# A change to a kernel

A Trainium2 kernel in raw Bass. Each change is traced through the code before it is run; then its result is given, and at the end why.

## The inputs

The reference program's inputs, by name, type and shape:

~~~text
x: float32 [32, 64, 128]
ctx_1024: float32 [32, 64, 128]
mask_1x1xSxS2_fk1: float32 [1, 1, 64, 64]
L0_attn_W_in: float32 [128, 2320]
L0_attn_conv_w: float32 [256, 4]
L0_attn_conv_b: float32 [256]
L0_attn_delta_param: float32 [16]
L0_attn_W_gate: float32 [128, 256]
L0_attn_norm_w: float32 [256]
L0_attn_W_out: float32 [256, 128]
L0_xattn_Wq: float32 [128, 128]
L0_xattn_bq: float32 [128]
L0_xattn_Wk: float32 [128, 128]
L0_xattn_bk: float32 [128]
L0_xattn_Wv: float32 [128, 128]
L0_xattn_bv: float32 [128]
L0_xattn_Wo: float32 [128, 128]
L0_xattn_bo: float32 [128]
L0_ffn_w_gate: float32 [16, 128]
L0_ffn_w1_e: float32 [16, 64, 128]
L0_ffn_w3_e: float32 [16, 64, 128]
L0_ffn_w2_e: float32 [16, 128, 64]
L0_ffn_w1_s: float32 [128, 128]
L0_ffn_w3_s: float32 [128, 128]
L0_ffn_w2_s: float32 [128, 128]
L1_attn_w_qkv: float32 [128, 384]
L1_attn_w_out: float32 [128, 128]
L1_attn_b_out: float32 [128]
L1_xattn_Wq: float32 [128, 128]
L1_xattn_Wkv: float32 [128, 256]
L1_xattn_Wout: float32 [128, 128]
L1_xattn_bout: float32 [128]
L1_ffn_proj_w: float32 [8, 128]
L1_ffn_proj_b: float32 [8]
L1_ffn_expert_bias: float32 [8]
L1_ffn_fc1_w: float32 [8, 256, 128]
L1_ffn_fc1_b: float32 [8, 256]
L1_ffn_fc2_w: float32 [8, 128, 256]
L1_ffn_fc2_b: float32 [8, 128]
L1_ffn_sh1_w: float32 [512, 128]
L1_ffn_sh1_b: float32 [512]
L1_ffn_sh2_w: float32 [128, 512]
L1_ffn_sh2_b: float32 [128]
~~~

## The kernel

This version passes the check below. Parts that the changes do not touch are left out, as marked.

~~~python
from contextlib import ExitStack
import concourse.bass as bass
from concourse import mybir
F32 = mybir.dt.float32
BF16 = mybir.dt.bfloat16
I32 = mybir.dt.int32
ALU = mybir.AluOpType
ACT = mybir.ActivationFunctionType
AX = mybir.AxisListType.X
P = 128
SEQ = 64
TOKENS = 2048
CHUNK = 512
NCH = TOKENS // CHUNK
TILES = CHUNK // P
SEQS = CHUNK // SEQ
# ... lines 17 to 23 left out
def _program(nc, ctx, dram, out, where_c, where_w):
# ... lines 25 to 28 left out
    bank = [ctx.enter_context(nc.psum_tensor(f"bank{k}", [P, 512], F32)) for k in range(8)]
# ... lines 30 to 33 left out
    w_sb = [sb(f"w{n}", [P, sum(k for _, k in w.values()) - (0 if n else skip0)]) for n, w in enumerate(where_w)]
# ... lines 35 to 37 left out
    def const_bf(name):
        return const(name).bitcast(BF16)
# ... lines 40 to 55 left out
    s_resid = sem("resid_ready")
# ... lines 57 to 63 left out
    def wait(eng, s, value):
        if isinstance(value, int) and value <= 0:
            return
        eng.wait_ge(s, value + 1 if any(s is one_ahead for one_ahead in (s_x, s_lnv, s_cen, s_t1, s_zt)) else value)
# ... lines 68 to 74 left out
    def norm_pe_centre(pe, t):
        wait(pe, s_resid, t + 1)
# ... lines 77 to 80 left out
    def norm_act_square(act, t, centred=None):
        if centred is None:
            wait(act, s_resid, t + 1)
# ... lines 84 to 106 left out
    def is_last(c):
        return isinstance(c, int) and c == NCH - 1
    def run(eng, fronts, pres, tails, opening):
        hook = nothing
# ... lines 111 to 127 left out
    def fold_mean(n):
        at = sum(t[3] for t in to_centre[:n])
        return wmean[:, at:at + to_centre[n][3]]
# ... lines 131 to 136 left out
    def carve(start):
        at = [start]
        def take(n):
            at[0] += n
            assert at[0] <= 24624, at[0]
            return arena[:, at[0] - n:at[0]]
        return take
    ident_bf = const_bf("ident_bf")
# ... lines 145 to 192 left out
    s_zt = sem("logits_stored")
# ... lines 194 to 233 left out
    sel16v = const_bf("sel16").rearrange("p (i n) -> p i n", i=8)
# ... lines 235 to 256 left out
                                      sem("windows_projected"))
    in_ab = const_sb[:, where_c["in_a"][0]:where_c["in_a"][0] + 2 * P].rearrange("p (w n) -> p w n", w=2)
    s_hs_read, s_wl, s_wb = sem("head_sums_read"), sem("window_log_sum"), sem("window_bounds")
    take = carve(6700)
    probT4 = [take(4 * CHUNK).rearrange("p (g b j q) -> p g b j q", g=4, b=2, j=4) for _ in range(2)]
    attn4 = [take(CHUNK), sb("attn4_odd", [P, CHUNK])[:]]
    maxT4 = [take(SEQ).bitcast(BF16) for _ in range(2)]
    take = carve(11840)
    q4 = take(CHUNK)
    qx4 = take(4 * CHUNK).rearrange("p (b j q) -> p b j q", b=SEQS, j=4)
    k4 = [ap.rearrange("p (b t) -> p b t", b=4) for ap in (take(4 * P), sb("k4_second", [P, 4 * P])[:], sb("k4_third", [P, 4 * P])[:])]
    kx4 = take(SEQS * 4 * P).rearrange("p (b j t) -> p b j t", b=SEQS, j=4)
    vx4_all = take(SEQS * 4 * P)
    vx4 = vx4_all.rearrange("p (b j g r) -> p b j g r", b=SEQS, j=4, g=4)
    xcat = take(2 * CHUNK).rearrange("p (b i t) -> p b i t", b=SEQS, i=2)
    max4_all = take(2 * SEQ)
    max4 = max4_all.bitcast(BF16).rearrange("p (i g r) -> p i g r", i=2, g=4)
    rden4 = rms_l[:, 0:P]
# ... lines 275 to 282 stand in the diff
    s_s4, s_mx4, s_mb4, s_tm4, s_mt4 = (sem("scores4"), sem("row_max4"), sem("row_max4_split"),
                                               sem("row_max4_turned"), sem("row_max4_copied"))
    s_t4, s_e4 = sem("scores4_by_key"), sem("exps4")
    s_pv4, s_rd4, s_o4, s_po4 = sem("pv4_ready"), sem("sum_inverse4"), sem("attn4_out"), sem("attn4_projected")
# ... lines 287 to 297 stand in the diff
        return slice(4 * (h % 2), 4 * (h % 2) + 4)
    zt = rms_l[:, P:2 * P].rearrange("p (k e) -> p k e", e=8)
    s_lg5 = sem("router5_logits")
    E5, CAP = 8, -(-(-(-TOKENS * 2 // 8) * 5) // 4)
    GELU_SET = 10
    take = carve(0)
    shared_x = take(TOKENS)
    act5 = [take(CHUNK) for _ in range(4)]
    combT5 = take(TOKENS // 2).bitcast(BF16)
    take = carve(6700)
    def small5(n, dt=F32):
        return take(n) if dt == F32 else take(-(-n // 2)).bitcast(BF16)
    def tiles5():
        return small5(P).rearrange("p (k e) -> p k e", e=E5)
    kw5, sg5, wt5, tmp5 = tiles5(), tiles5(), tiles5(), tiles5()
    eq5, ra5, rb5 = (small5(16 * 12).rearrange("p (k e) -> p k e", e=12) for _ in range(3))
    m85 = tiles5()
    tm5, ti5, tn5 = small5(16), small5(16), small5(16)
# ... lines 316 to 324 left out
    ones_bf, earlier_bf = const_bf("ones"), const_bf("earlier")
    sel8v = const_bf("sel8").rearrange("p (e n) -> p e n", e=E5)
# ... lines 327 to 373 left out
    def _(pool):
        def centre_weights():
            for n, (stage, name, first, many) in enumerate(to_centre):
# ... lines 377 to 380 left out
                pool.tensor_tensor(v, v, m.unsqueeze(2).to_broadcast([P, many, P]), ALU.add).then_inc(s_fold, 1)
# ... lines 382 to 386 left out
        def front0(c, hook, nxt):
            if not is_first(c):
                hook(0)
            for k in range(TILES):
# ... lines 391 to 393 left out
                pool.tensor_tensor(decay[k % 2], a.unsqueeze(2).to_broadcast([P, NH, SEQ]),
                                   const("upto").unsqueeze(1).to_broadcast([P, NH, SEQ]), ALU.mult).then_inc(s_R, 1)
# ... lines 396 to 415 left out
        def pre3(c, piece):
            if piece == 4:
# ... lines 418 to 420 left out
                pool.tensor_tensor(win, win, winv3.unsqueeze(2).to_broadcast([P, 2, 4, P]), ALU.mult).then_inc(s_wn, 1)
# ... lines 422 to 439 left out
        def stage4():
            pool.wait_ge(s_const, 16)
            for h in range(HALVES):
                wait(pool, s_qc4, h + 1)
                wait(pool, s_t4, 4 * (2 * h - 2))
                q = half_tokens(q4, h % 2).rearrange("p (b q) -> p b q", b=4)
                for j in range(4):
                    pool.tensor_tensor(qx4[:, half_rows(h), j, :], q,
                                       const("inner")[:, j:j + 1].unsqueeze(2).to_broadcast([P, 4, SEQ]), ALU.mult).then_inc(s_qx4, 1)
# ... lines 449 to 452 left out
    def _(act):
# ... lines 454 to 468 left out
        def front0(c, hook, nxt):
# ... lines 470 to 502 left out
            for m in range(2):
                wait(act, s_tr, 2 * c + m + 1)
                wait(act, s_y, 4 * c)
                for b in range(2):
                    r = slice(64 * b, 64 * b + 64)
# ... lines 508 to 530 left out
        def pre1(c, piece):
# ... lines 532 to 537 left out
            if piece == 1:
                wait(act, s_pv, 4 * c)
                for q, bk in enumerate((5, 0)):
                    wait(act, s_vp, 2 * c + q + 1)
                    for h2 in range(2):
                        for i in range(2):
                            r, o = slice(64 * h2, 64 * h2 + 64), 16 * i + 8 * h2
# ... lines 545 to 583 left out
        def tail1(c, part):
            if part == 1:
                norm_act_square(act, NCH + c)
            if part == 2:
                norm_act_rstd(act, NCH + c, load=is_last(c))
# ... lines 589 to 627 left out
        def pre3(c, piece):
            if piece == 0:
                for n, dst in enumerate((lq, lk[:, :, 2:2 + SEQ])):
# ... lines 631 to 639 left out
            if piece == 2:
                for n, (a, b) in enumerate(((0, 4), (4, 6))):
# ... lines 642 to 675 left out
            if part == 1:
                norm_act_square(act, 3 * NCH + c)
            if part == 2:
                norm_act_rstd(act, 3 * NCH + c, load=False)
        def k_copy4(h):
            wait(act, s_k4, h + 1)
            wait(act, s_t4, 4 * (2 * h - 4))
            act.activation(k4[h % 3], bank[4][:].rearrange("p (b t) -> p b t", b=4), ACT.Copy).then_inc(s_kx4, 1)
        def k_by_head4(h):
            wait(act, s_kx4, 5 * h + 1)
            wait(act, s_s4, 2 * (2 * h - 2))
            for j in range(4):
                act.activation(kx4[:, half_rows(h), j, :], k4[h % 3], ACT.Copy, scale=const("inner")[:, j:j + 1])\
                   .then_inc(s_kx4, 1)
        def v_by_head4(h):
            wait(act, s_v4, h + 1)
            wait(act, s_pv4, 2 * h - 2)
            for j in range(4):
# ... lines 694 to 702 stand in the diff
            wait(act, s_tm4, k + 1)
            wait(act, s_t4, 4 * k - 4)
            act.activation(maxT4[k % 2], turned4, ACT.Copy).then_inc(s_mt4, 1)
        def opening4(piece):
            if piece == 3:
                k_copy4(0)
                k_by_head4(0)
        def stage4(hook):
            act.wait_ge(s_z4, 2)
# ... lines 712 to 731 stand in the diff
        def tail4(c, part):
            if part == 1:
                norm_act_square(act, 4 * NCH + c)
            if part == 2:
                norm_act_rstd(act, 4 * NCH + c, load=False)
        def shared5(c, hook):
            if c == 0:
                for part in range(4):
                    hook(part)
                load_set(act, GELU_SET)
            for n in range(4):
                wait(act, s_sf1, 4 * c + n + 1)
                wait(act, s_sf2, 4 * c + n - 3)
                act.activation(act5[n], bank[n][:], ACT.Gelu, bias=w(5, "sb1")[:, n:n + 1]).then_inc(s_sge, 1)
                if c == 0 and n == 0:
                    wait(act, s_zt, NCH)
                    act.wait_ge(s_pv4, 4 * NCH)
                    act.wait_ge(s_t4, 16 * NCH)
# ... lines 750 to 775 left out
        def stage5(hook):
            for c in range(NCH):
                shared5(c, hook)
            for q in range(AHEAD_EXPERTS):
                for half in range(2):
                    gelu_ahead5(2 * q + half)
# ... lines 782 to 798 left out
    def _(dve):
        def setup_dve():
# ... lines 801 to 803 left out
            for n, ahead in enumerate((s_x, s_lnv, s_cen, s_t1, s_zt)):
# ... lines 805 to 817 left out
            dve.tensor_tensor(dtz[:], dt, w(0, "delta").unsqueeze(1).to_broadcast([P, NH, NH]), ALU.add).then_inc(s_dtc, 1)
# ... lines 819 to 824 left out
        def front0(c, hook, nxt):
# ... lines 826 to 858 left out
            for u in range(8):
                k, half = u // 2, u % 2
# ... lines 861 to 863 left out
                dve.tensor_tensor(Ms[k % 2][:, 8 * half:8 * half + 8, :],
                                  bank[4 + half][:].rearrange("p (h t) -> p h t", h=8), Ls[half], ALU.mult)\
# ... lines 866 to 872 left out
            if is_first(c):
# ... lines 874 to 876 left out
                for n, b in enumerate((w(3, "bo"), w(4, "bo"), w(5, "sb2"))):
# ... lines 878 to 882 left out
        def tail0(c, part):
            if part == 0:
# ... lines 885 to 890 left out
                dve.tensor_tensor(resid[:], resid[:], cols(c), ALU.add).then_inc(s_resid, 1)
            if part == 1:
                norm_dve_scale(dve, c, c, bank[6][:])
        def pre1(c, piece):
            if piece == 0:
# ... lines 896 to 898 left out
                dve.tensor_copy(cdup, ctx_c.rearrange("p (b t) -> p b t", b=SEQS).unsqueeze(2)
                                .to_broadcast([P, SEQS, 2, SEQ])).then_inc(s_cd, 1)
# ... lines 901 to 906 left out
        def front1(c, hook, nxt):
            if is_first(c):
# ... lines 909 to 911 left out
                dve.tensor_tensor(qb[:], const("group"), w(1, "bq").to_broadcast([P, 4]), ALU.mult).then_inc(s_p1, 1)
                dve.tensor_tensor(kb[:], const("inner"), w(1, "bk").to_broadcast([P, 4]), ALU.mult).then_inc(s_p1, 1)
# ... lines 914 to 919 left out
            def masked(u):
                wait(dve, s_s, 8 * c + u + 1)
                wait(dve, s_tp, 8 * c + u - 2)
                dve.tensor_tensor(prob[u % 3].rearrange("p (h t) -> p h t", h=8),
                                  bank[2 + u % 3][:].rearrange("p (h t) -> p h t", h=8),
                                  mneg[:].unsqueeze(1).to_broadcast([P, 8, SEQ]), ALU.add).then_inc(s_ms, 1)
# ... lines 926 to 928 left out
            def less_max(u):
                wait(dve, s_mx, 8 * c + u + 1)
                s = prob[u % 3].rearrange("p (h t) -> p h t", h=8)
                dve.tensor_tensor(s, s, rowmax[u % 3][:].unsqueeze(2).to_broadcast([P, 8, SEQ]), ALU.subtract).then_inc(s_sb, 1)
# ... lines 933 to 954 left out
        def tail1(c, part):
            t = NCH + c
            if part == 0:
# ... lines 958 to 960 left out
                dve.scalar_tensor_tensor(out=resid[:], in0=bank[7][:], scalar=bcen[:, 0:1], in1=cols(c), op0=ALU.add,
                                         op1=ALU.add).then_inc(s_resid, 1)
            if part == 1:
                norm_dve_scale(dve, t, c)
        def routing(c):
# ... lines 966 to 971 left out
            def b4(ap, n):
                return ap.unsqueeze(2).to_broadcast([P, ap.shape[1], n])
# ... lines 974 to 995 left out
            other = g4.unsqueeze(2).to_broadcast([P, 4, 4, 4])
            mine = g4.unsqueeze(3).to_broadcast([P, 4, 4, 4])
# ... lines 998 to 1002 left out
            step(dve.tensor_tensor(gbv, gbv, const("below4").unsqueeze(1).to_broadcast([P, 4, 16]), ALU.mult))
# ... lines 1004 to 1028 left out
            fourth = m8[:, :, 3:4].to_broadcast([P, 4, 16])
# ... lines 1030 to 1134 left out
        def tail2(c, part):
            t = 2 * NCH + c
            if part == 0:
# ... lines 1138 to 1140 left out
                dve.tensor_tensor(resid[:], bank[5][:], cols(c), ALU.add).then_inc(s_resid, 1)
            if part == 1:
                norm_dve_scale(dve, t, c)
        def pre3(c, piece):
            if piece == 0:
# ... lines 1146 to 1148 left out
                for o in range(6):
                    k = lk[:, :, o:o + 63:2].unsqueeze(3).to_broadcast([P, SEQS, SEQ // 2, 2])
                    dve.tensor_tensor(qk[:, o].rearrange("p (b m i) -> p b m i", b=SEQS, i=2), q, k, ALU.mult)\
                       .then_inc(s_qk, 1)
            if piece == 1:
                wait(dve, s_hs_read, 2 * c + 2)
                for n, a in enumerate((2, 0)):
                    dve.tensor_reduce(wmax[:, n], sco[:, a:a + 4, :].rearrange("p o n -> p n o"), AX, ALU.max).then_inc(s_wm, 1)
            if piece == 2:
                wait(dve, s_sp, 6 * c)
                for n, a in enumerate((2, 0)):
                    wait(dve, s_wm, 2 * c + n + 1)
                    dve.tensor_tensor(win[:, n], sco[:, a:a + 4, :], wmax[:, n].unsqueeze(1).to_broadcast([P, 4, P]),
# ... lines 1162 to 1166 left out
        def front3(c, hook, nxt):
# ... lines 1168 to 1176 left out
            for n in range(6):
# ... lines 1178 to 1182 left out
                v = lv[:, :, o:o + 63:2].unsqueeze(3).to_broadcast([P, SEQS, SEQ // 2, 2])
# ... lines 1184 to 1193 left out
        def tail3(c, part):
            t = 3 * NCH + c
            if part == 0:
                wait(dve, s_po3, c + 1)
                wait(dve, s_x, t)
                dve.scalar_tensor_tensor(out=resid[:].rearrange("p (k n) -> p k n", k=TILES),
                                         in0=const("windows").unsqueeze(1).to_broadcast([P, TILES, P]), scalar=bcen[:, 1:2],
                                         in1=bank[7][:].rearrange("p (k n) -> p k n", k=TILES), op0=ALU.mult, op1=ALU.add)\
                   .then_inc(s_resid, 1)
            if part == 1:
                norm_dve_scale(dve, t, c)
        def inputs4(h):
            wait(dve, s_v4, h - 1)
            wait(dve, s_x, 3 * NCH + h // 2 + 1)
            for i, src in enumerate((ctxT, xT)):
                dve.tensor_copy(xcat[:, half_rows(h), i, :], half_tokens(src, h).rearrange("p (b t) -> p b t", b=4))\
                   .then_inc(s_xc, 1)
        def q_copy4(h):
# ... lines 1212 to 1214 left out
            dve.tensor_scalar(half_tokens(q4, h % 2), projected_q4[h][:, 0:HALF], 8.0 ** -0.5, None, ALU.mult).then_inc(s_qc4, 1)
        def maxima4(k, half):
            wait(dve, s_s4, 2 * k + half + 1)
            wait(dve, s_mb4, 2 * k - 2)
            for n in range(2):
                g = 2 * half + n
                dve.tensor_reduce(rowmax4[k % 2][:, 4 * g:4 * g + 4], bank[n][:].rearrange("p (j t) -> p j t", j=4), AX,
                                  ALU.max).then_inc(s_mx4, 1)
        def split4(k):
            high, low = max4[:, k % 2, :, 0:4], max4[:, k % 2, :, 4:8]
            top = rowmax4[k % 2][:].rearrange("p (g j) -> p g j", g=4)
            if k == 0:
                dve.wait_ge(s_z4, 2)
            wait(dve, s_mx4, 4 * k + 4)
            wait(dve, s_tm4, k - 1)
            dve.tensor_copy(high, top).then_inc(s_mb4, 1)
            wait(dve, s_mb4, 2 * k + 1)
            dve.tensor_tensor(low, top, high, ALU.subtract).then_inc(s_mb4, 1)
        def divided4(k):
            wait(dve, s_pv4, k + 1)
            wait(dve, s_o4, k)
            dve.reciprocal(rden4, bank[4][:, P:2 * P]).then_inc(s_rd4, 1)
            wait(dve, s_rd4, k + 1)
            wait(dve, s_po4, k // 4 - 1)
            dve.tensor_tensor(attn4[k // 4 % 2][:, (k % 4) * P:(k % 4 + 1) * P], bank[4][:, 0:P], rden4, ALU.mult).then_inc(s_o4, 1)
        def opening4(piece):
            if piece == 0:
                inputs4(0)
            if piece == 2:
                q_copy4(0)
            if piece == 3:
                inputs4(1)
        def stage4(hook):
            for i in range(PAIRS + 2):
                if i < PAIRS:
# ... lines 1250 to 1270 stand in the diff
        def tail4(c, part):
            t = 4 * NCH + c
            if part == 0:
                wait(dve, s_po4, c + 1)
                wait(dve, s_x, t)
                settled(dve)
                dve.scalar_tensor_tensor(out=resid[:], in0=bank[7][:], scalar=bcen[:, 2:3], in1=cols(c), op0=ALU.add,
                                         op1=ALU.add).then_inc(s_resid, 1)
            if part == 1:
                wait(dve, s_rstd, t + 1)
                dve.tensor_tensor(xs[:], resid[:], rstd[:], ALU.mult).then_inc(s_xs, 1)
                norm_dve_scale(dve, t, c)
            if part == 3:
                dve.wait_ge(s_w[5], 16)
                wait(dve, s_lg5, c + 1)
                z = zt[:, TILES * c:TILES * (c + 1), :] if isinstance(c, int) else zt[:, bass.ds(c * TILES, TILES), :]
                dve.tensor_tensor(z, bank[7][:, HALF:HALF + TILES * 8].rearrange("p (k e) -> p k e", e=8),
                                  w(5, "br").unsqueeze(1).to_broadcast([P, TILES, 8]), ALU.add).then_inc(s_zt, 1)
# ... lines 1289 to 1307 left out
        def weights5():
# ... lines 1309 to 1314 left out
            def by(ap):
                return ap.unsqueeze(2).to_broadcast([P, 16, E5])
# ... lines 1317 to 1320 left out
            step(dve.tensor_tensor(sg5, sg5, w(5, "be").unsqueeze(1).to_broadcast([P, 16, E5]), ALU.add))
# ... lines 1322 to 1331 left out
            second = m85[:, :, 1:2].to_broadcast([P, 16, E5])
# ... lines 1333 to 1347 left out
        def search(it):
            done = SEARCH_OPS * it + 1
            by_e = cand.bitcast(F32).unsqueeze(1).to_broadcast([P, 16, E5])
# ... lines 1351 to 1370 left out
        def kept5():
# ... lines 1372 to 1377 left out
            thrb = thr.bitcast(F32).unsqueeze(1).to_broadcast([P, 16, E5])
# ... lines 1379 to 1394 left out
            step(dve.tensor_tensor(kw5, bank[5][:, P:2 * P].rearrange("p (k e) -> p k e", e=E5),
                                   room.unsqueeze(1).to_broadcast([P, 16, E5]), ALU.is_lt))
# ... lines 1397 to 1453 left out
        def tail5(place, part):
            t, c = 5 * NCH + place, NORM_ORDER[place]
            if part == 0:
# ... lines 1457 to 1459 left out
                if c < AHEAD:
                    wait(dve, s_ca, E5 * c + E5)
                    wait(dve, s_cb6, (E5 + 1) * (c + 1))
                    dve.tensor_tensor(resid[:], bank[6][:], total, ALU.add).then_inc(s_resid, 1)
                else:
                    wait(dve, s_f2, 17 * (c - AHEAD) + 17)
                    dve.tensor_tensor(resid[:], bank[3][:], total, ALU.add).then_inc(s_resid, 1)
# ... lines 1467 to 1471 left out
    def _(pe):
        def setup_pe():
            pe.wait_ge(s_bc, 32)
            for h in range(NH):
                r = slice(64 * (h % 2), 64 * (h % 2) + 64)
# ... lines 1477 to 1488 left out
        def front0(c, hook, nxt):
# ... lines 1490 to 1525 left out
            def l_g(k):
                wait(pe, s_R, 4 * c + k + 1)
                for half in range(2):
                    u = 2 * k + half
                    if k == 0:
                        wait(pe, s_gt, 2 * c + 1 + half)
                    else:
                        wait(pe, s_L, 8 * c + u - 1)
                    pe.matmul(bank[2 + half][:].rearrange("p (h t) -> p h t", h=8), ident_bf,
                              const_bf("acausal").unsqueeze(1).to_broadcast([P, 8, SEQ]), start=True, stop=False)
                    pe.matmul(bank[2 + half][:], const("later"),
                              decay[k % 2][:, 8 * half:8 * half + 8, :].rearrange("p h t -> p (h t)"),
                              start=False, stop=True).then_inc(s_l, 1)
                for half in range(2):
                    u = 2 * k + half
# ... lines 1541 to 1546 left out
                    for b in range(2):
                        q = (2 * k + b) * SEQ
                        mm = pe.matmul(bank[4 + half][64 * b:64 * b + 64, :].rearrange("p (h t) -> p h t", h=8),
                                       xs[:, q:q + SEQ], V[:, 8 * half:8 * half + 8, q:q + SEQ], start=True, stop=True)
# ... lines 1551 to 1591 left out
        def pre1(c, piece):
# ... lines 1593 to 1599 left out
            if piece == 1:
                wait(pe, s_cd, c + 1)
                for q, bk in enumerate((5, 0)):
# ... lines 1603 to 1679 left out
        def pre2(c, piece):
# ... lines 1681 to 1686 left out
            if piece == 1:
                wait(pe, s_h, 9 * c)
                wait(pe, s_rc, R_OPS * (c + 1))
                pe.matmul(bank[4][:, 0:16], ident_bf, cparts[:, 0, 0, :], start=True, stop=True)
                for k in range(TILES):
                    mm = pe.transpose(bank[4][0:48, :].bitcast(BF16)[:, k * P:(k + 1) * P],
                                      cparts[:, k].rearrange("p i e -> p (i e)"), ident_bf)
                mm.then_inc(s_ctp, 1)
        def front2(c, hook, nxt):
# ... lines 1696 to 1702 left out
            for n in range(9 + 2):
# ... lines 1704 to 1722 left out
                if n >= 2:
                    if n == 2:
                        wait(pe, s_resid, 2 * NCH + c)
# ... lines 1726 to 1728 left out
                if n == 1:
                    wait(pe, s_ct, c + 1)
                    if not is_last(c):
                        wait(pe, s_rt, c + 1)
                if n == 2:
                    wait(pe, s_h, 9 * c + 2)
                    nxt(0)
                    if not is_last(c):
# ... lines 1737 to 1769 left out
        def front3(c, hook, nxt):
            if is_first(c):
# ... lines 1772 to 1777 left out
                pe.wait_ge(s_resid, 3 * NCH)
# ... lines 1779 to 1784 left out
            for n, o in enumerate((0, 1, 4, 5, 2, 3)):
# ... lines 1786 to 1797 left out
                if n == 2:
                    if not is_first(c):
                        hook(1)
                    nxt(1)
            if not is_first(c):
                hook(2)
        def tail3(c, part):
            t = 3 * NCH + c
            if part == 0:
                wait(pe, s_lnv, t)
                pe.matmul(bank[7][:], ident, cols(c), start=True, stop=False)
                for n in range(3):
                    wait(pe, s_wvs, 3 * c + n + 1)
                    mm = pe.matmul(bank[7][:], w(3, "wo"), wvs[:, n, :], start=False, stop=(n == 2))
                mm.then_inc(s_po3, 1)
            if part == 2:
                norm_pe_var(pe, t)
        def rows(g):
# ... lines 1816 to 1822 stand in the diff
                      start=True, stop=True).then_inc(s_k4, 1)
        def q_project4(h):
# ... lines 1825 to 1831 stand in the diff
            mm.then_inc(s_v4, 1)
        def scores4(k, half):
            groups, key_groups = (2 * half, 2 * half + 1), KEY_GROUPS[2 * half:2 * half + 2]
            b0, e0 = 2 * (k % 4), 2 * ((k - 1) % 2)
            if k < PAIRS:
                wait(pe, s_kx4, 5 * (k // 2) + 5)
                wait(pe, s_qc4, k // 2 + 1)
                wait(pe, s_mx4, 4 * k + 2 * half)
            if k > 0:
# ... lines 1841 to 1876 stand in the diff
            for j in range(4):
                for g in KEY_GROUPS:
                    mm = pe.matmul(by_key[g][:].rearrange("p (b j q) -> p b j q", b=2, j=4)[:, :, j, :],
                                   neg_head[rows(g), j, :], maxT4[k % 2][rows(g), :].rearrange("p (b q) -> p b q", b=2),
                                   start=False, stop=True, skip_group_check=True)
                    if j == 3:
                        mm.then_inc(s_t4, 1)
        def turn4(k):
            wait(pe, s_mb4, 2 * k + 2)
            if k == 0:
                wait(pe, s_resid, 4 * NCH)
            if k == 1:
                wait(pe, s_lnv, 4 * NCH)
            if k % 2 == 0:
                wait(pe, s_qc4, min(k // 2 + 2, HALVES))
            if k in OUT_AT:
                wait(pe, s_resid, 4 * NCH + OUT_AT[k] + 1)
            if k in VAR_AT4:
                wait(pe, s_lnv, 4 * NCH + VAR_AT4[k] + 1)
            if k in LOGITS_AT:
                wait(pe, s_zt, LOGITS_AT[k] + 1)
            pe.transpose(turned4, max4[:, k % 2].rearrange("p g r -> p (g r)"), ident_bf).then_inc(s_tm4, 1)
        def pv4(k):
            wait(pe, s_e4, 4 * k + 4)
            wait(pe, s_o4, k)
            wait(pe, s_vx4, 4 * (k // 2) + 4)
            b0 = 2 * (k % 4)
            for b in range(2):
                for j in range(4):
                    for g in range(4):
                        pe.matmul(bank[4][32 * g:32 * g + 32, 64 * b:64 * b + 64], vx4[:, b0 + b, j, g, :],
                                  probT4[k % 2][:, g, b, j, :], start=(j == 0), stop=(j == 3))
            for j in range(4):
                for g in range(4):
                    mm = pe.matmul(bank[4][32 * g:32 * g + 32, P:2 * P].rearrange("p (b q) -> p b q", b=2), ones128[:, j, :],
                                   probT4[k % 2][:, g, :, j, :], start=(j == 0), stop=(j == 3))
            mm.then_inc(s_pv4, 1)
        def keep_warm(n):
            for _ in range(n):
                pe.matmul(by_key[1][:], ident_bf, const_bf("sel8")[:, 0:CHUNK], start=True, stop=True)
        def opening4(piece):
            if piece == 1:
                pe.wait_ge(s_w[4], 16)
                pe.wait_ge(s_c3, 3 * NCH)
                k_project4(0)
                q_project4(0)
        def stage4(hook):
            pe.wait_ge(s_wv, 6 * NCH)
            pe.wait_ge(s_hs_read, 2 * NCH)
            for i in range(PAIRS + 2):
                if i <= PAIRS:
# ... lines 1928 to 1940 stand in the diff
                    q_project4(i // 2 + 1)
                if i == 1:
                    hook(2)
                if i in OUT_AT:
# ... lines 1945 to 1973 stand in the diff
            if part == 3:
                pe.wait_ge(s_w[5], 16)
                wait(pe, s_xs, 2 * NCH + c + 1)
                wait(pe, s_zt, c)
                for k in range(TILES):
                    mm = pe.matmul(bank[7][:, HALF + 8 * k:HALF + 8 * k + 8], xs[:, k * P:(k + 1) * P], w(5, "wr"), start=True, stop=True)
                mm.then_inc(s_lg5, 1)
        def count(it):
            wait(pe, s_part, it + 1)
            pe.matmul(bank[5][:, 0:E5], ones_bf, npart, start=True, stop=True).then_inc(s_cnt, 1)
        def shared5(c, hook, it):
            for n in range(8):
                if n < 4:
                    wait(pe, s_sge, 4 * c + n - 3)
                    pe.matmul(bank[n][:], s1v[:, n, :], cols(c), start=True, stop=True).then_inc(s_sf1, 1)
                else:
                    if n == 4:
                        wait(pe, s_shx, c)
# ... lines 1992 to 2003 left out
        def down_ahead5(q):
            if q == 0:
                wait(pe, s_zt, NCH)
                wait(pe, s_lnv, 5 * NCH)
            wait(pe, s_eo, q - 1)
            for half in range(2):
                m = 2 * q + half
                wait(pe, s_ge, m + 1)
                pe.matmul(bank[6 + q % 2][:], f2v[:, m % 16, :], gelu_ahead[m % 8], start=(half == 0), stop=(half == 1))\
                  .then_inc(s_fd, 1)
        def ranks5(part):
# ... lines 2015 to 2021 left out
            if part == 2:
                pe.wait_ge(s_rk, 3)
                pe.wait_ge(s_shx, NCH)
                for k in range(16):
                    mm = pe.transpose(bank[4 + k // 8][0:24, :].bitcast(BF16)[:, (k % 8) * P:(k % 8 + 1) * P],
                                      cpart5[:, k].rearrange("p i e -> p (i e)"), ident_bf)
                mm.then_inc(s_tr5, 1)
        def experts_ahead5(it):
            for q in range(AHEAD_EXPERTS):
                for half in range(2):
                    up_ahead5(2 * q + half)
# ... lines 2033 to 2055 left out
        def spread_ahead5(c, e):
            if c == 0 and e == 0:
                wait(pe, s_eo, AHEAD_EXPERTS)
            elif e == 0:
                wait(pe, s_resid, 5 * NCH + NORM_ORDER.index(c - 1) + 1)
# ... lines 2061 to 2069 left out
        def experts5(c):
            lag = 3
            for i in range(16 + lag):
# ... lines 2073 to 2083 left out
                if i == lag and c > AHEAD:
                    wait(pe, s_resid, 5 * NCH + NORM_ORDER.index(c - 1) + 1)
# ... lines 2086 to 2090 left out
        def stage5(hook):
# ... lines 2092 to 2094 left out
            pe.wait_ge(s_o4, 4 * NCH)
# ... lines 2096 to 2113 left out
def _layouts(np, a):
    B, S, D = a["x"].shape
# ... lines 2116 to 2119 left out
    def rows(v):
        return np.broadcast_to(np.ascontiguousarray(v).reshape(1, -1), (128, v.size))
# ... lines 2122 to 2141 left out
    w1 = dict(wbT=wbT, wcT=wcT, w_x=W_in[:, :di], w_dt=W_in[:, di + 2 * nh * ds:],
              delta=rows(a["L0_attn_delta_param"]), w_gate=wgp.reshape(D, -1), w_out=wop.reshape(128, -1),
# ... lines 2144 to 2157 left out
    w6 = dict(wr=a["L1_ffn_proj_w"].T, br=rows(a["L1_ffn_proj_b"]), be=rows(a["L1_ffn_expert_bias"]),
# ... lines 2159 to 2164 left out
def _constants(np):
    f32 = np.float32
    p = np.arange(128)
    c = np.arange(128)
    s, b = p % 64, p // 64
    out = {}
    out["ident"] = np.eye(128)
    out["centre"] = np.eye(128) - 1.0 / 128
    out["mean"] = np.full((128, 128), 1.0 / 128)
    bp = (p // 16) % 2
    out["rows_of"] = np.stack([np.broadcast_to((bp == k)[:, None], (128, 128)) for k in range(2)], 1)
    out["later"] = (b[:, None] == b[None, :]) & (s[:, None] > s[None, :])
    out["upto"] = s[:, None] <= np.arange(64)[None, :]
    out["acausal"] = np.where(np.arange(64)[None, :] < s[:, None], -30000.0, 0.0)
    out["group"] = (c[:, None] // 32 == np.arange(4)[None, :]) / np.sqrt(8.0)
    out["inner"] = (c[:, None] // 8) % 4 == np.arange(4)[None, :]
    o64 = np.zeros((128, 2, 32))
    for par in range(2):
        for h2 in range(2):
            o64[64 * h2:64 * h2 + 64, par, 16 * par + 8 * h2:16 * par + 8 * h2 + 8] = 1
    out["ones64"] = o64
    o128 = np.zeros((128, 4, 32))
# ... lines 2187 to 2198 stand in the diff
        for e in range(16):
            sel[16 * part + e, e // 2, 64 * (e % 2):64 * (e % 2) + 64] = 1
    out["sel16"] = sel
    sel = np.zeros((128, 8, 128))
    for part in range(3):
        for e in range(8):
            sel[8 * part + e, e, :] = 1
    out["sel8"] = sel
    out["below4"] = np.broadcast_to(np.tril(np.ones((4, 4)), -1).reshape(1, 16), (128, 16))
    out["head_sum"] = (c[:, None] // 16 == np.arange(32)[None, :])
    hx = np.zeros((128, 4, 128))
    for k in range(4):
        for h in range(8):
            hx[32 * k + h, k, 16 * h:16 * h + 16] = 1
    out["head_spread"] = hx
    t = np.arange(128) % 64
    out["in_a"] = np.broadcast_to((t < 62)[None, :], (128, 128))
    out["in_b"] = np.broadcast_to((t >= 2)[None, :], (128, 128))
    out["windows"] = np.broadcast_to(np.where((t < 2) | (t >= 62), 1.0, 2.0)[None, :], (128, 128))
# ... lines 2218 to 2224 stand in the diff
    at, where = 0, {}
    for k, v in parts.items():
        where[k] = (at, v.shape[1])
        at += v.shape[1]
    return np.ascontiguousarray(np.concatenate(list(parts.values()), 1)), where
def kernel(**inputs):
    import numpy as np
    import concourse.bacc as bacc
    from concourse import mybir
    from concourse.bass_utils import run_bass_kernel_spmd
    data, weights = _layouts(np, {k: np.asarray(v) for k, v in inputs.items()})
    arrays = {"x": np.ascontiguousarray(data["x"]), "ctx": np.ascontiguousarray(data["ctx"])}
    arrays["consts"], where_c = _pack(np, _constants(np))
    where_w = []
    for n, w in enumerate(weights):
        arrays[f"w{n}"], where = _pack(np, w)
        where_w.append(where)
    nc = bacc.Bacc("TRN2", target_bir_lowering=False, num_devices=1)
# ... lines 2243 to 2248 left out
~~~

## The check

Each version is built for the chip and then run in the instruction-level simulator with its race detector on. The run must end, and the outputs must be finite and agree with the reference within bounds. A version can fail by a data race, a semaphore race, a deadlock, NaN or inf, wrong values, a read of memory that it has not written, or a refusal by the build. The simulator fills memory that was never written with NaN and refuses most reads of bytes that still belong to an earlier tile.

## Change 1, to the kernel above

~~~diff
--- before.py
+++ after.py
@@ -275,8 +275,7 @@
     rowmax4 = [sb(f"rowmax4_{i}", [P, 16]) for i in range(2)]
     ones128 = const("ones128").rearrange("p (j r) -> p j r", j=4)
     neg_head = const_bf("negative_head").rearrange("p (j t) -> p j t", j=4)
-    eye32 = const_bf("eye32")
-    late_key, early_query = (const_bf(n).rearrange("p (h t) -> p h t", h=2) for n in ("late_key", "early_query"))
+    eye64, late_key, early_query = const_bf("eye64"), const_bf("late_key"), const_bf("early_query")
     s_z4, s_xc, s_k4, s_q4, s_v4 = (sem("v4_zeros"), sem("ctx_and_x_side_by_side"), sem("k4_projected"), sem("q4_projected"),
                                     sem("v4_projected"))
     s_kx4, s_qc4, s_qx4, s_vx4 = sem("k4_copied_and_by_head"), sem("q4_copied"), sem("q4_by_head"), sem("v4_by_head")
@@ -287,11 +286,11 @@
     turned4 = bank[7][:, 0:SEQ].bitcast(BF16)
     by_key = [bank[n] for n in (2, 3, 5, 6)]
     KEY_GROUPS = (2, 3, 0, 1)
-    projected_q4 = [bank[6], bank[5]] + [bank[7]] * (2 * NCH - 2)
+    projected_q4 = [bank[6]] + [bank[7]] * (2 * NCH - 1)
     PAIRS, HALVES = 4 * NCH, 2 * NCH
     HALF = CHUNK // 2
-    OUT_AT, VAR_AT4 = {7: 0, 11: 1, 15: 2}, {9: 0, 13: 1, 16: 2}
-    SCALE_AT4, LOGITS_AT = {10: 0, 14: 1, 16: 2}, {12: 0, 15: 1, 17: 2}
+    OUT_AT, VAR_AT4 = {5: 0, 9: 1, 13: 2}, {7: 0, 11: 1, 15: 2}
+    SCALE_AT4, LOGITS_AT = {8: 0, 12: 1, 16: 2}, {10: 0, 14: 1, 16: 2}
     def half_tokens(ap, h):
         return ap[:, h * HALF:(h + 1) * HALF]
     def half_rows(h):
@@ -694,9 +693,10 @@
                 act.activation(vx4[:, half_rows(h), j, :, 8 * j:8 * j + 8],
                                bank[4][:].rearrange("p (b g r) -> p b g r", b=4, g=4)[:, :, :, 8 * j:8 * j + 8],
                                ACT.Copy).then_inc(s_vx4, 1)
-        def exps4(k):
+        def exps4(k, pair):
             wait(act, s_pv4, k - 1)
-            for n, g in enumerate(KEY_GROUPS):
+            for n in (2 * pair, 2 * pair + 1):
+                g = KEY_GROUPS[n]
                 wait(act, s_t4, 4 * k + n + 1)
                 act.activation(probT4[k % 2][:, g].rearrange("p b j q -> p (b j q)"), by_key[g][:], ACT.Exp).then_inc(s_e4, 1)
         def maxima_copy4(k):
@@ -712,20 +712,21 @@
             hook(1)
             for i in range(PAIRS + 2):
                 h = i // 2 + 1 if i % 2 == 0 else i // 2
+                if 1 <= i <= PAIRS:
+                    maxima_copy4(i - 1)
+                    exps4(i - 1, 0)
                 if i % 2 == 0 and h < HALVES:
                     k_copy4(h)
                 if i % 2 and h < HALVES:
                     v_by_head4(h)
+                if 1 <= i <= PAIRS:
+                    exps4(i - 1, 1)
                 if i == 1:
                     hook(2)
                 if i in VAR_AT4:
                     tail4(VAR_AT4[i], 2)
                 if i in OUT_AT:
                     tail4(OUT_AT[i], 1)
-                if 1 <= i <= PAIRS:
-                    exps4(i - 1)
-                if i < PAIRS:
-                    maxima_copy4(i)
                 if i % 2 == 0 and h < HALVES:
                     k_by_head4(h)
             return lambda part: tail4(NCH - 1, part)
@@ -1250,21 +1251,21 @@
                     maxima4(i, 0)
                 if i == 0:
                     hook(0)
+                if i >= 2:
+                    divided4(i - 2)
+                if i == 2:
+                    hook(1)
+                if i in SCALE_AT4:
+                    tail4(SCALE_AT4[i], 1)
+                if i < PAIRS:
+                    maxima4(i, 1)
+                    split4(i)
                 if i % 2 == 0 and i // 2 + 1 < HALVES:
                     q_copy4(i // 2 + 1)
                 if i in LOGITS_AT:
                     tail4(LOGITS_AT[i], 3)
                 if i in OUT_AT:
                     tail4(OUT_AT[i], 0)
-                if i < PAIRS:
-                    maxima4(i, 1)
-                    split4(i)
-                if i >= 2:
-                    divided4(i - 2)
-                if i == 2:
-                    hook(1)
-                if i in SCALE_AT4:
-                    tail4(SCALE_AT4[i], 1)
                 if i % 2 and i // 2 + 2 < HALVES:
                     inputs4(i // 2 + 2)
             return lambda part: tail4(NCH - 1, part)
@@ -1816,7 +1817,7 @@
             return slice(32 * g, 32 * g + 32)
         def k_project4(h):
             wait(pe, s_xc, 2 * h + 2)
-            wait(pe, s_o4, 2 * h - 4)
+            wait(pe, s_o4, 2 * h - 3)
             wait(pe, s_vx4, 4 * (h - 1))
             wait(pe, s_kx4, 5 * h - 4)
             pe.matmul(bank[4][:], w(4, "wk"), xcat[:, half_rows(h)].rearrange("p b i t -> p (b i t)"),
@@ -1825,7 +1826,7 @@
             pe.matmul(projected_q4[h][:, 0:HALF], w(4, "wq"), half_tokens(xT, h), start=True, stop=True).then_inc(s_q4, 1)
         def v_project4(h):
             wait(pe, s_kx4, 5 * min(h + 1, HALVES - 1) + 1)
-            wait(pe, s_o4, 2 * h - 1)
+            wait(pe, s_o4, 2 * h)
             for b in range(4):
                 mm = pe.matmul(bank[4][:, b * P:(b + 1) * P], xcat[:, 4 * (h % 2) + b].rearrange("p i t -> p (i t)"),
                                w(4, "wv"), start=True, stop=True)
@@ -1841,36 +1842,34 @@
                 wait(pe, s_kx4, 5 * ((k - 1) // 2) + 1)
                 wait(pe, s_qx4, 4 * ((k - 1) // 2) + 4)
                 wait(pe, s_e4, 4 * (k - 1) - 2 + 2 * half)
-            for part in range(2):
-                at = slice(SEQ * part, SEQ * part + SEQ)
-                if k < PAIRS:
+            if k < PAIRS:
+                for g in groups:
+                    for b in range(2):
+                        q = (b0 + b) * SEQ
+                        pe.matmul(bank[g % 2][64 * b:64 * b + 64, :], q4[rows(g), q:q + SEQ],
+                                  kx4[rows(g), b0 + b].rearrange("p j t -> p (j t)"), start=True, stop=True)
+            if k > 0:
+                for b in range(2):
+                    for g in key_groups:
+                        for h in range(2):
+                            o = slice(64 * h, 64 * h + 64)
+                            pe.matmul(by_key[g][o, 256 * b:256 * b + 256], k4[(k - 1) // 2 % 3][rows(g), e0 + b, o],
+                                      qx4[rows(g), 2 * ((k - 1) % 4) + b].rearrange("p j q -> p (j q)"),
+                                      start=(b == 0), stop=True, skip_group_check=(b == 1))
+            def half_rows_of(g):
+                return slice(64 * (g % 2), 64 * (g % 2) + 64)
+            if k > 0:
+                for g in key_groups:
+                    pe.matmul(by_key[g][64:128, :].rearrange("p (a q) -> p a q", q=SEQ), eye64[half_rows_of(g)],
+                              early_query[half_rows_of(g)].unsqueeze(1).to_broadcast([64, 8, SEQ]), start=False, stop=True,
+                              skip_group_check=True)
+            if k < PAIRS:
+                for b in range(2):
                     for g in groups:
                         scored = bank[g % 2][:].rearrange("p (j t) -> p j t", j=4)
-                        for b in range(2):
-                            q = (b0 + b) * SEQ
-                            pe.matmul(scored[64 * b:64 * b + 64, :, at], q4[rows(g), q:q + SEQ], kx4[rows(g), b0 + b, :, at],
-                                      start=(part == 0), stop=True, skip_group_check=(part == 1))
-                if k > 0:
-                    for g in key_groups:
-                        pe.matmul(by_key[g][:, 256 * part:256 * part + 256], k4[(k - 1) // 2 % 3][rows(g), e0 + part, :],
-                                  qx4[rows(g), 2 * ((k - 1) % 4) + part].rearrange("p j q -> p (j q)"), start=(part == 0),
-                                  stop=True, skip_group_check=(part == 1))
-            if k > 0:
-                for h in range(2):
-                    for g in key_groups:
-                        o = 64 + 32 * h
-                        pe.matmul(by_key[g][o:o + 32, :].rearrange("p (a q) -> p a q", q=SEQ), eye32[rows(g)],
-                                  early_query[rows(g), h].unsqueeze(1).to_broadcast([32, 8, SEQ]), start=False, stop=True,
-                                  skip_group_check=True)
-            if k < PAIRS:
-                for g in groups:
-                    scored = bank[g % 2][:].rearrange("p (j t) -> p j t", j=4)
-                    for b in range(2):
-                        for h in range(2):
-                            o = 64 * b + 32 * h
-                            mm = pe.matmul(scored[o:o + 32, :, SEQ:], eye32[rows(g)],
-                                           late_key[rows(g), h].unsqueeze(1).to_broadcast([32, 4, SEQ]), start=False, stop=True,
-                                           skip_group_check=True)
+                        mm = pe.matmul(scored[64 * b:64 * b + 64, :, SEQ:], eye64[half_rows_of(g)],
+                                       late_key[half_rows_of(g)].unsqueeze(1).to_broadcast([64, 4, SEQ]), start=False, stop=True,
+                                       skip_group_check=True)
                 mm.then_inc(s_s4, 1)
         def less_max4(k):
             wait(pe, s_mt4, k + 1)
@@ -1928,13 +1927,27 @@
                     scores4(i, 0)
                 if i == 0:
                     hook(0)
+                if 1 <= i <= PAIRS:
+                    turn4(i - 1)
+                if i >= 2:
+                    if i % 2:
+                        wait(pe, s_kx4, 5 * min(i // 2 + 1, HALVES - 1) + 1)
+                    else:
+                        wait(pe, s_vx4, 4 * (i // 2))
+                    pv4(i - 2)
+                else:
+                    keep_warm(6)
+                if i <= PAIRS:
+                    scores4(i, 1)
+                if 1 <= i <= PAIRS:
+                    less_max4(i - 1)
                 if i % 2 == 0 and i // 2 + 1 < HALVES:
                     k_project4(i // 2 + 1)
                 if i % 2 and i // 2 < HALVES:
                     v_project4(i // 2)
                 wait(pe, s_mt4, min(i, PAIRS))
                 if i == 0:
-                    wait(pe, s_qc4, 1)
+                    wait(pe, s_resid, 4 * NCH)
                 if i in LOGITS_AT:
                     tail4(LOGITS_AT[i], 3)
                 if i % 2 == 0 and i // 2 + 1 < HALVES:
@@ -1945,29 +1958,13 @@
                     tail4(OUT_AT[i], 0)
                 if i in VAR_AT4:
                     tail4(VAR_AT4[i], 2)
-                if i == 0:
-                    keep_warm(6)
-                if i <= PAIRS:
-                    scores4(i, 1)
-                if 1 <= i <= PAIRS:
-                    less_max4(i - 1)
-                if i >= 2:
-                    if i % 2 == 0:
-                        wait(pe, s_kx4, 5 * min(i // 2 + 1, HALVES - 1) + 1)
-                    else:
-                        wait(pe, s_vx4, min(4 * (i // 2) + 4, 4 * HALVES))
-                    pv4(i - 2)
-                if i == 0:
-                    keep_warm(6)
-                if i < PAIRS:
-                    turn4(i)
             return lambda part: tail4(NCH - 1, part)
         def tail4(c, part):
             t = 4 * NCH + c
             if part == 0:
                 wait(pe, s_o4, 4 * c + 4)
                 wait(pe, s_lnv, t)
-                wait(pe, s_zt, c if c > 1 else 0)
+                wait(pe, s_zt, NCH - 1 if is_last(c) else 0)
                 pe.matmul(bank[7][:], w(4, "wo"), attn4[c % 2], start=True, stop=True).then_inc(s_po4, 1)
             if part == 2:
                 norm_pe_var(pe, t)
@@ -2187,12 +2184,12 @@
     for j in range(4):
         o128[:, j, 8 * j:8 * j + 8] = 1
     out["ones128"] = o128
-    r, half = p % 32, np.arange(2)[None, :, None]
+    r = p % 32
     out["negative_head"] = -1.0 * ((r[:, None] < 8) & (r[:, None] % 4 == np.arange(4)[None, :]))[:, :, None].repeat(128, 2)
-    out["eye32"] = r[:, None] == np.arange(32)[None, :]
-    at = np.arange(64)[None, None, :]
-    out["late_key"] = np.where(at > 32 * half + r[:, None, None], -1e30, 0.0)
-    out["early_query"] = np.where(32 * half + r[:, None, None] > at, -1e30, 0.0)
+    at = np.arange(64)[None, :]
+    out["eye64"] = s[:, None] == at
+    out["late_key"] = np.where(at > s[:, None], -1e30, 0.0)
+    out["early_query"] = np.where(s[:, None] > at, -1e30, 0.0)
     out["ident_bf"] = np.eye(128)
     sel = np.zeros((128, 8, 128))
     for part in range(3):
@@ -2218,7 +2215,7 @@
     out["earlier"] = p[:, None] < p[None, :]
     out["ones"] = np.ones((128, 128))
     out = {k: np.ascontiguousarray(v.reshape(128, -1).astype(f32)) for k, v in out.items()}
-    for k in ("ident_bf", "acausal", "sel16", "sel8", "ones", "earlier", "negative_head", "eye32", "late_key", "early_query"):
+    for k in ("ident_bf", "acausal", "sel16", "sel8", "ones", "earlier", "negative_head", "eye64", "late_key", "early_query"):
         out[k] = np.ascontiguousarray((out[k].view(np.uint32) >> 16).astype(np.uint16)).view(f32)
     return out
 def _pack(np, parts):
~~~

### Trace

1. The hunks, in order.
- Constants: `eye32` and the two-part `late_key`/`early_query` become `eye64` and flat [128, 64] bf16 masks.
- `projected_q4[1]` moves from bank 5 to bank 7. OUT is now {5,9,13}, VAR {7,11,15}, SCALE {8,12,16}, LOGITS {10,14,16}.
- ACT: `exps4(k, pair)` is split in two. `maxima_copy4(i-1)` comes first, with k/v copies between the two halves.
- DVE: `divided4`, the hook and scale precede `maxima4(i,1)` and `split4`. `q_copy4`, the logits add and the residual add follow.
- PE waits: `k_project4` has `s_o4` 2h-3, and `v_project4` has 2h.
- `scores4`: 64-row outputs and 64x64 masks.
- PE stage 4: `turn4(i-1)`, `pv4(i-2)`, `scores4(i,1)`, `less_max4(i-1)`, then projections and tails. `tail4` part 0 waits on `s_zt` only for the last tile.
- `_constants` and the bf16 pack list follow.

2. Constants. `s` is `p % 64`, so `s[:, None] == at` has shape [128, 64]. Truncation and `view(f32)` give 32 fp32 columns, and `const_bf` bitcasts them back to 64. The name list contains `eye64`. The constants shrink, so no space sum is needed. `r` still feeds `negative_head`.

3. Mask values. `eye64[half].T @ late_key[half]` gives row t the value -1e30 where key > t, on `scored[64b:64b+64, :, SEQ:]`, whose rows are queries. `early_query` puts -1e30 where key > query, on key rows 64:128. K=64, M=64 and N=256 or 512 stay within one bank. Rows start at 0 or 64 on both sides. Values are right.

4. Written bits. Does the second h matmul with start=True destroy the first? For b=0, h=0 writes rows 0:64 and h=1 writes rows 64:128. The Trainium skill's PSUM page says the clear covers the bank times the quadrants written, so the two are separate. For b=1, start=False meets clear bits in columns 256:512 and overwrites. The masks then add onto set bits. In `scores4` queries, each b starts its own 64 rows over all 512 columns. This closes.

5. Row tiles. For g=1 the score product uses rows 32:64 and its mask uses rows 64:128, both into bank 1. For g=2 it is 64:96 against 0:64. The old `eye32[rows(g)]` kept one row tile per group. The skill's PSUM page says different row tiles may not access one bank at the same time, and measures the error for tiles of one tiling mode. Here the sizes differ (32 and 64 rows). The TensorE page says matmuls start and complete in order, though tiles may overlap. At k=0 the neighbour `scores g=1, b=1` writes quadrants 2,3 while mask b=0 writes quadrants 0,1, and mask b=1 for g=1 comes three matmuls after that score. Whether same-quadrant overlap is possible on silicon with differing sizes is not shown here. The printed lines do not show whether the check models it, so this remains open as a risk.

6. First trips. PE i=0: `scores4(0,0)` needs kx4 5 and qc4 1, both from the opening. Then come hook(0), keep_warm on bank 3, and `scores4(0,1)`, which needs mx4 2. DVE `maxima4(0,0)` gives that before its own hook(0). `k_project4(1)` needs xc 4 and kx4 1. The PE then waits s_resid 16, which DVE hook(0) gives, and `q_project4(1)` may write bank 7. DVE does maxima, split and `q_copy4(1)`. No cycle.
PE i=1: `scores4(1,0)` writes banks 5 and 6 after qc4 1. `turn4(0)` needs qc4 2, given by DVE i=0. keep_warm touches bank 3 before `scores4(1,1)` starts it afresh. `less_max4(0)` needs mt4 1, which ACT's first action at i=1 gives. `v_project4(0)` needs kx4 6, from `k_copy4(1)` at ACT i=0.

7. Middle trip, i=6. PE: `scores4(6,0)` needs e4 18, which is `exps4(4,0)` at ACT i=5. `turn4(5)` needs s_resid 17 from DVE i=5. The even branch waits vx4 12, given at ACT i=5. `pv4(4)` needs e4 20 and o4 4. `scores4(6,1)` needs mx4 26. `less_max4(5)` then feeds both exps halves. `k_project4(4)` needs o4 5: DVE `divided4(4)` comes before `maxima4(6,1)` and needs only `pv4(4)`. ACT: `exps4(5,0)`, then `k_copy4(4)` with k4 5, then `exps4(5,1)`. The less_max increments all precede the k increment on PE, so this does not deadlock.

8. Bank 4. Readers are k_copy, v_by_head and divided. k_project at even i waits o4 i-1 and vx4 4(h-1). v_project at i=2h+1 waits o4 2h, so `divided4(2h-1)` is finished, and kx4 covers the k copy. The pv4 at odd i waits for the k copy; at even i it waits for the v copy. At i=17 the bound is 5*7+1=36, which `k_copy4(7)` reaches. Closed.

9. Bank 7. Printed line numbers leave no wait inside `q_project4`, so does something else protect it? `wait(pe, s_mt4, min(i, PAIRS))` drains the turned maxima. The next `turn4(i)` for even i waits qc4 i/2+2, exactly the copy issued at DVE i. At i=5, `turn4(4)` has already waited qc4 4, so tail part 0 overwrites nothing live; `turn4(5)` then waits for the residual. Var at 7: `turn4(6)` waited qc4 5, and `turn4(7)` waits lnv. Logits at 10: PE writes logits and then q; DVE copies q and then adds logits; `turn4(10)` waits zt. At 13 there is no zt wait any more; only tile 0's logits have been written by then, and they are covered by that turn. At i=14 there is no q projection. Logits at 16 have no later turn, and the last part 0 waits `s_zt` 3. Closed.

10. Shared buffers. `tail4(1,0)` at 9 needs o4 8 (`divided4(7)`, DVE i=9) and follows the scale at 8. Scale at 12 rewrites `xs` after DVE's logits add at 10 saw lg5. Scale 16 precedes logits 16 and follows logits 14. `attn4` reuse: `divided4(8)` needs po4 1, given at i=5. `probT4` halves both follow `wait(act, s_pv4, k - 1)`. `maxT4` has its t4 wait, `max4` its tm4 k-1, and `k4` three slots with t4 4(2h-4). The hidden lines of `q_copy4` precede a copy that now runs later on DVE, after `maxima4(i,1)` saw all scores of pair i.

11. Last trips. i=16: `scores4(16,*)` performs only the key part, `turn4(15)` needs lnv from VAR 15, and pv4(14) and less_max4(15) follow. DVE i=16 runs `divided4(14)`, scale tile 2 and the logits add, matching PE's order. ACT does `exps4(15, 0/1)`. i=17: `pv4(15)` and `divided4(15)` bring o4 to 16. The counts end as stage 5's `s_o4` and `s_pv4` waits ask.

12. Weighing. Counts, bank hand-overs and mask values all close. The riskiest new access is the new occupant of bank 7, `q_project4(1)`, closed by `wait(pe, s_resid, 4 * NCH)` before it and the qc4 wait in `turn4(0)` after it. The remaining doubt is step 5's mask from another row tile into the same bank, which would be a bank conflict if the check models it. The forecast is a pass.

Verdict before the run: it passes the check (chance of passing: 72 in 100).

### Result

The version passed the check. It also gave the right result on a Trainium2 chip.

## Why change 1 passed

A near version failed with a data race:

~~~text
PsumBankConflict: PSUM bank conflict (core 0): DVE READ(bank5) and the earlier PE WRITE(bank5) both use PSUM bank 5, partitions 0-31, and nothing orders them: the earlier instruction is PE instruction #1728 and engine DVE is only synchronized with PE instructions through #1719.
Prior Instruction I-6725 :  PE Matmult out=[dt.float32@bank5_set+256:[[512, 64], [1, 256]]] in=[dt.float32@sb_arena_set+1588544:[[24624, 32], [1, 256]], dt.float32@sb_arena_set+1590464:[[24624, 32], [1, 64]]] start_tensor_calc=False stop_tensor_calc=True tile_size=(32, 64) tile_position=(64, 0) 
[cut]
~~~

From that version to this one:

~~~diff
--- before.py
+++ after.py
@@ -287,5 +287,5 @@
     by_key = [bank[n] for n in (2, 3, 5, 6)]
     KEY_GROUPS = (2, 3, 0, 1)
-    projected_q4 = [bank[6], bank[5]] + [bank[7]] * (2 * NCH - 2)
+    projected_q4 = [bank[6]] + [bank[7]] * (2 * NCH - 1)
     PAIRS, HALVES = 4 * NCH, 2 * NCH
     HALF = CHUNK // 2
@@ -1947,4 +1947,6 @@
                     v_project4(i // 2)
                 wait(pe, s_mt4, min(i, PAIRS))
+                if i == 0:
+                    wait(pe, s_resid, 4 * NCH)
                 if i in LOGITS_AT:
                     tail4(LOGITS_AT[i], 3)
~~~

The easiest place to break was the bank that holds the second half's query projection. PE now issues `turn4(i - 1)` one trip later, after `scores4(i, 0)`. `scores4(1, 0)` waits for `s_qc4` only to k // 2 + 1 = 1, which is `q_copy4(0)`, and its key groups 2 and 3 write banks 5 and 6.

The near version kept `projected_q4[1]` in bank 5. Its message shows a PE write to bank 5, columns 256 onward, 32x64 tile at (64, 0). That is the key product of group 2, b = 1, h = 0. The DVE read is likely `q_copy4(1)`, and nothing made PE wait for it.

In the kernel before, `turn4(0)` closed trip 0 with `wait(pe, s_qc4, min(k // 2 + 2, HALVES))`, value 2, ahead of `scores4(1, 0)`. Here `q_project4(1)` uses bank 7, which `scores4` never writes. The next PE write to bank 7 is `turn4(0)`, behind that same wait. On entry, `wait(pe, s_resid, 4 * NCH)` holds the projection until the residual adds counted to 16, which read bank 7 in `tail3`, are done. Removing that entry wait alone was not run.

The deciding rule, that accesses of two engines to one bank and quadrant must be ordered, is in the message and in the Trainium skill's PSUM page.

The trace in hindsight. The forecast was right. Steps 6 and 12 decided it: bank 7 is entered behind s_resid 16 and left behind qc4 2, while `scores4(1,0)` writes banks 5 and 6 after qc4 1 only.

Step 5 is false in "comes three matmuls after that score". With `for b` outside `for g`, the masks run b0 g0, b0 g1, b1 g0, b1 g1, so that mask is the fourth matmul after the score, with three between.

Step 5's doubt about row tiles is settled for this run by the simulator pass and the right result on the chip; no general rule follows. Step 6's statement that DVE hook(0) gives s_resid 16 rests on left-out lines of `run`. Step 10 allows for the hidden lines of `q_copy4`.

To carry over. When a PE instruction carrying a semaphore wait moves behind other PSUM writes, list the banks those writes touch and check that each still has its own wait for the last DVE reader, here `q_copy4(1)` against `scores4(1, 0)`.
